# A change to a kernel

A Trainium2 kernel in raw Bass. Each change is traced through the code before it is run; then its result is given, and at the end why.

## The inputs

The reference program's inputs, by name, type and shape:

~~~text
L0_attn_x: float32 [2, 2048, 256]
L0_attn_Wq: float32 [256, 256]
L0_attn_Wk: float32 [256, 256]
L0_attn_Wv: float32 [256, 256]
L0_attn_Wu: float32 [256, 256]
L0_attn_Wo: float32 [256, 256]
L0_ffn_W_r: float32 [256, 256]
L0_ffn_W_k: float32 [256, 256]
L0_ffn_W_v: float32 [256, 256]
L0_ffn_mu_r: float32 [256]
L0_ffn_mu_k: float32 [256]
~~~

## The kernel

This version passes the check below. Parts that the changes do not touch are left out, as marked.

~~~python
from contextlib import ExitStack
import concourse.bass as bass
from concourse import mybir
F32 = mybir.dt.float32
F32R = mybir.dt.float32r
I32 = mybir.dt.int32
ALU = mybir.AluOpType
ACT = mybir.ActivationFunctionType
AX_X = mybir.AxisListType.X
P = 128
D = 256
HALVES = D // P
HEAD = 16
TILES = 4
BLOCK = TILES * P
ROW = TILES * D
BANK = 512
LN_EPS = 1e-5
NORM_EPS = 1e-12
RSQRT_MAGIC = 0x5F3759DF
NEWTON_STEPS = 3
IN_LOOP = 3
WEIGHTS = ("ffn_k", "ffn_r", "ffn_v", "k", "v", "u", "q")
PHASE1_FFN = ("ffn_r", "ffn_v")
PLAIN = ("ffn_r", "ffn_v", "o")
def macaron(nc, x, w_t, mu_r, mu_k, out):
    tokens = x.shape[0]
    batches, seq = 2, tokens // 2
    NB = tokens // BLOCK
    BB = seq // BLOCK
    assert x.shape[1] == D and seq % BLOCK == 0 and NB == batches * BB and BB >= IN_LOOP
    with ExitStack() as ctx:
        def sb(name, shape, dt=F32):
            return ctx.enter_context(nc.sbuf_tensor(name, shape, dt))
        def sem(name):
            return ctx.enter_context(nc.semaphore(name))
        xs = sb("xs", [P, NB * ROW])
        silu_u = sb("silu_u", [P, NB * ROW])
        q_store = sb("q_store", [P, NB * HALVES * BLOCK])
        kv_part = sb("kv_part", [P, NB * D])
        w_raw = silu_u[:, 0:len(WEIGHTS) * HALVES * D].rearrange(
            "p (n c e) -> p n c e", n=len(WEIGHTS), c=HALVES)
        split_both = [n for n in WEIGHTS if n not in PHASE1_FFN]
# ... lines 44 to 62 left out
        xt = sb("xt", [P, HALVES, 1 + BLOCK])
        mix = sb("mix", [P, 2, HALVES, BLOCK])
        mix_k_hi = sb("mix_k_hi", [P, HALVES, BLOCK], F32R)
        mix_k_lo = sb("mix_k_lo", [P, HALVES, BLOCK], F32R)
        act_k = sb("act_k", [P, HALVES, BLOCK])
        gate = sb("gate", [P, 2, BANK])
        x2_hi = sb("x2_hi", [P, HALVES, BLOCK], F32R)
        x2_lo = sb("x2_lo", [P, HALVES, BLOCK], F32R)
        k_tok = kv_bd[:, ROW:2 * ROW].rearrange("p (t d) -> p t d", t=TILES)
        v_tok = sb("v_tok", [P, TILES, D])
        q_blk = sb("q_blk", [P, HALVES * BLOCK])
        heads = ROW // HEAD
        head_ss = sb("head_ss", [P, heads])
        head_rn = sb("head_rn", [P, heads])
        head_y = sb("head_y", [P, heads])
        head_t = sb("head_t", [P, heads])
        head_half = head_t[:].bitcast(I32)
        with ExitStack() as phase1_memory:
            def sb1(name, shape):
                return phase1_memory.enter_context(nc.sbuf_tensor(name, shape, F32R))
            w_ffn1 = [sb1(f"w_ffn1_{part}", [P, HALVES, len(PHASE1_FFN) * D]) for part in ("hi", "lo")]
            mix_r_hi = sb1("mix_r_hi", [P, HALVES, BLOCK])
            mix_r_lo = sb1("mix_r_lo", [P, HALVES, BLOCK])
            act_hi = sb1("act_hi", [P, HALVES, BLOCK])
            act_lo = sb1("act_lo", [P, HALVES, BLOCK])
        w_all = sb("w_plain", [P, len(PLAIN), HALVES, D])
        w_plain = {name: w_all[:, n, :, :] for n, name in enumerate(PLAIN)}
        squares = sb("squares", [P, 2, BANK])
        scale_u = sb("scale_u", [P, ROW])
        gout = sb("gout", [P, TILES, D])
        g_t = sb("g_t", [P, HALVES, BLOCK])
        mix_hi, mix_lo = (mix_k_hi, mix_r_hi), (mix_k_lo, mix_r_lo)
        w_parts = {name: (*w_both, slice(n * D, (n + 1) * D)) for n, name in enumerate(split_both)}
        w_parts |= {name: (*w_ffn1, slice(n * D, (n + 1) * D)) for n, name in enumerate(PHASE1_FFN)}
        ps01 = ctx.enter_context(nc.psum_tensor("ps01", [P, 2, BANK], F32))
        ps23 = ctx.enter_context(nc.psum_tensor("ps23", [P, 2, BANK], F32))
        ps45 = ctx.enter_context(nc.psum_tensor("ps45", [P, 2, BANK], F32))
        ps67 = ctx.enter_context(nc.psum_tensor("ps67", [P, 2, BANK], F32))
        s_x_in = sem("s_x_in")
        s_w_in = [sem(f"s_w_in_{n}") for n in WEIGHTS]
        s_mu_in = sem("s_mu_in")
        s_const = sem("s_const")
        s_plain = sem("s_plain")
        s_zero = sem("s_zero")
        s_keep = sem("s_keep")
        s_w_hi = sem("s_w_hi")
        s_w_lo = sem("s_w_lo")
        s_bn = {k: sem("s_bn" + k) for k in "AB"}
        s_mv = {k: sem("s_mv" + k) for k in "AB"}
        s_pool = {k: sem("s_pool" + k) for k in "AB"}
        s_ln = {k: sem("s_ln" + k) for k in "AB"}
        s_xn = {k: sem("s_xn" + k) for k in "AB"}
        s_t = {k: sem("s_t" + k) for k in "AB"}
        s_xn0 = sem("s_xn0")
        s_halo = sem("s_halo")
        s_xt = sem("s_xt")
        s_prev = sem("s_prev")
        s_mix = sem("s_mix")
        s_mix_hi = [sem(f"s_{rk}hi") for rk in "kr"]
        s_mix_lo = [sem(f"s_{rk}lo") for rk in "kr"]
        s_k = sem("s_k")
        s_r = sem("s_r")
        s_relu_k = sem("s_relu_k")
        s_act_k = sem("s_act_k")
        s_act_hi = sem("s_act_hi")
        s_act_lo = sem("s_act_lo")
        s_gate = sem("s_gate")
        s_f = sem("s_f")
        s_gated = sem("s_gated")
        s_x1 = sem("s_x1")
        s_x2_hi = sem("s_x2_hi")
        s_x2_lo = sem("s_x2_lo")
        s_kv = sem("s_kv")
        s_kv_tok = sem("s_kv_tok")
        s_u = sem("s_u")
        s_sig_u = sem("s_sig_u")
        s_silu = sem("s_silu")
        s_q = sem("s_q")
        s_relu_q = sem("s_relu_q")
        s_kvs = sem("s_kvs")
        s_kv_part = sem("s_kv_part")
        s_sum = sem("s_sum")
        s_kv_first = sem("s_kv_first")
        s_kv_bd = sem("s_kv_bd")
        s_q_back = sem("s_q_back")
        s_o = sem("s_o")
        s_sq = sem("s_sq")
        s_ss = sem("s_ss")
        s_newton = sem("s_newton")
        s_rn = sem("s_rn")
        s_scale_0 = sem("s_scale_0")
        s_scale_1 = sem("s_scale_1")
        s_gout = sem("s_gout")
        s_gt = sem("s_gt")
        s_g = sem("s_g")
        s_wo = sem("s_wo")
        s_x2 = sem("s_x2")
        s_x3 = sem("s_x3")
        s_f_last = sem("s_f_last")
        s_gated_last = sem("s_gated_last")
        s_x3_last = sem("s_x3_last")
        s_out = sem("s_out")
        NEWTON_OPS = 3 + 3 * NEWTON_STEPS - 1
        def row(tile, block, start=0, n=ROW):
            return tile[:, bass.ds(block * ROW + start, n)]
        def scale_half(engine, j, n):
            return engine.tensor_tensor(
                scale_u[:, n * BANK:(n + 1) * BANK].rearrange("p (g e) -> p g e", e=HEAD),
                row(silu_u, j, n * BANK, BANK).rearrange("p (g e) -> p g e", e=HEAD),
                head_rn[:, n * heads // 2:(n + 1) * heads // 2].unsqueeze(2).to_broadcast(
                    [P, heads // 2, HEAD]), ALU.mult)
        block = ctx.enter_context(nc.Block())
        def load_weights(eng, which):
            for n in which:
                eng.dma_start(w_raw[:, n, :, :], w_t[WEIGHTS[n]].rearrange("(c p) e -> p c e", p=P)
                              ).then_inc(s_w_in[n], 16)
        @block.sync
        def _(sp):
            def load_x(b):
                if b > 0:
                    sp.wait_ge(s_x_in, b * 16)
                sp.dma_start(row(xs, b).rearrange("p (t d) -> p t d", t=TILES),
                             x[bass.ds(b * BLOCK, BLOCK), :].rearrange("(t p) d -> p t d", p=P)
                             ).then_inc(s_x_in, 16)
            def load_q(j):
                sp.wait_ge(s_relu_q, (j + 1) * HALVES)
                if j > 0:
                    sp.wait_ge(s_o, j * 2)
                sp.dma_start(q_blk[:], row(q_store, j)).then_inc(s_q_back, 16)
            def load_plain(name):
                sp.dma_start(w_plain[name], w_t[name].rearrange("(c p) e -> p c e", p=P)).then_inc(s_plain, 16)
            def store_x(b):
                sp.wait_ge(s_x3, (b + 1) * 2)
                sp.dma_start(out[bass.ds(b * BLOCK, BLOCK), :].rearrange("(t p) d -> p t d", p=P),
                             row(xs, b).rearrange("p (t d) -> p t d", t=TILES)).then_inc(s_out, 16)
            def store_tile_of_last(t):
                sp.wait_ge(s_x3_last, t + 1)
                sp.dma_start(out[bass.ds((NB - 1) * BLOCK + t * P, P), :],
                             row(xs, NB - 1, t * D, D)).then_inc(s_out, 16)
            load_x(0)
            load_weights(sp, range(2, len(WEIGHTS)))
            for b in range(1, NB):
                load_x(b)
            load_q(0)
            sp.wait_ge(s_f, 2 * NB)
# ... lines 208 to 218 left out
            sp.wait_ge(s_out, 16 * (NB - 1 + TILES))
        @block.gpsimd
        def _(pool):
            nc.gpsimd.memset(ident[:], 0.0).then_inc(s_const, 1)
            nc.gpsimd.memset(head_mask[:], 1.0 / HEAD).then_inc(s_const, 1)
            nc.gpsimd.memset(minus_half[:], -0.5).then_inc(s_const, 1)
            nc.gpsimd.memset(zeros[:], 0.0).then_inc(s_const, 1)
            pool.wait_ge(s_const, 4)
            nc.gpsimd.affine_select(out=ident[:], in_=ident[:], compare_op=ALU.not_equal, fill=1.0, base=0,
                                    pattern=[[-1, P]], channel_multiplier=1).then_inc(s_const, 1)
            by_head = head_mask[:].rearrange("p (h e) -> p h e", e=HEAD)
            nc.gpsimd.affine_select(out=by_head, in_=by_head, compare_op=ALU.is_ge, fill=0.0, base=0,
                                    pattern=[[-HEAD, P // HEAD], [0, HEAD]],
                                    channel_multiplier=1).then_inc(s_const, 1)
            pool.wait_ge(s_const, 6)
            nc.gpsimd.affine_select(out=by_head, in_=by_head, compare_op=ALU.is_ge, fill=0.0, base=HEAD - 1,
                                    pattern=[[HEAD, P // HEAD], [0, HEAD]],
                                    channel_multiplier=-1).then_inc(s_const, 1)
            def ln_scales(kind, n, first=False, second=False):
                pool.wait_ge(s_mv[kind], (n + 1) * TILES)
                nc.gpsimd.tensor_tensor(neg_mean[kind][:], zeros[:], meanvar[kind][:, :, 0],
                                        ALU.subtract).then_inc(s_pool[kind], 1)
                nc.gpsimd.tensor_scalar(var_eps[kind][:], meanvar[kind][:, :, 1], 1.0, LN_EPS,
                                        ALU.mult, ALU.add).then_inc(s_pool[kind], 1)
                pool.wait_ge(s_pool[kind], (n + 1) * 2)
                if not first:
                    pool.wait_ge(s_xn[kind], n * TILES - (2 if kind == "A" else 0))
                    if second:
                        pool.wait_ge(s_xn0, 2)
                nc.gpsimd.tensor_tensor(rstd[kind][:], var_eps[kind][:], minus_half[:],
                                        ALU.pow).then_inc(s_ln[kind], 1)
                pool.wait_ge(s_ln[kind], n * 2 + 1)
                nc.gpsimd.tensor_tensor(shift[kind][:], neg_mean[kind][:], rstd[kind][:],
                                        ALU.mult).then_inc(s_ln[kind], 1)
            def k_low(f, first=False):
                for h in range(HALVES):
                    pool.wait_ge(s_mix_hi[0], f * 2 + h + 1)
                    if not first and h == 0:
                        pool.wait_ge(s_k, f * 2)
                    nc.gpsimd.tensor_tensor(mix_lo[0][:, h, :], mix[:, 0, h, :],
                                            mix_hi[0][:, h, :].bitcast(F32),
                                            ALU.subtract).then_inc(s_mix_lo[0], 1)
            def square_k(f):
                for h in range(HALVES):
                    pool.wait_ge(s_act_hi, f * 2 + h + 1)
                    nc.gpsimd.tensor_tensor(act_k[:, h, :], act_k[:, h, :], act_k[:, h, :],
                                            ALU.mult).then_inc(s_act_k, 1)
            def act_low(f):
                for h in range(HALVES):
                    pool.wait_ge(s_act_k, f * 2 + h + 1)
                    if h == 0:
                        pool.wait_ge(s_f, f * 2)
                    nc.gpsimd.tensor_tensor(act_lo[:, h, :], act_k[:, h, :],
                                            act_hi[:, h, :].bitcast(F32), ALU.subtract).then_inc(s_act_lo, 1)
            def scale_second_gate(j, first=False):
                pool.wait_ge(s_rn, j + 1)
                if not first:
                    pool.wait_ge(s_gout, j * 2)
                scale_half(nc.gpsimd, j, 1).then_inc(s_scale_1, 1)
            def add_ffn2(f, halves=(0, 1)):
                b = f - NB
                for n in halves:
                    pool.wait_ge(s_gated, f * 2 + n + 1)
                    xb = row(xs, b, n * BANK, BANK)
                    nc.gpsimd.tensor_tensor(xb, xb, gate[:, n, :], ALU.add).then_inc(s_x3, 1)
            ln_scales("A", 0, first=True)
            k_low(0, first=True)
            ln_scales("A", 1, second=True)
            k_low(1)
            ln_scales("B", 0, first=True)
            with pool.Fori(1, NB - 1) as i:
                ln_scales("A", i + 1)
                square_k(i)
                act_low(i)
                k_low(i + 1)
                ln_scales("B", i)
            square_k(NB - 1)
            act_low(NB - 1)
            ln_scales("B", NB - 1)
            scale_second_gate(0, first=True)
            ln_scales("A", NB)
            scale_second_gate(1)
            with pool.Fori(2, NB) as j:
                k_low(j + (NB - 2))
                ln_scales("A", j + (NB - 1))
                scale_second_gate(j)
                add_ffn2(j + (NB - 2))
            k_low(2 * NB - 2)
            ln_scales("A", 2 * NB - 1)
            add_ffn2(2 * NB - 2, halves=(0,))
            k_low(2 * NB - 1)
            add_ffn2(2 * NB - 2, halves=(1,))
        @block.scalar
        def _(act):
            load_weights(act, range(2))
            act.dma_start(mu[:, 0, :], mu_k).then_inc(s_mu_in, 16)
            act.dma_start(mu[:, 1, :], mu_r).then_inc(s_mu_in, 16)
            def split_weights(lo, hi):
                for n in range(lo, hi):
                    act.wait_ge(s_w_in[n], 16)
                    w_hi, _, cols = w_parts[WEIGHTS[n]]
                    nc.scalar.activation(w_hi[:, :, cols], w_raw[:, n, :, :], ACT.Identity,
                                         scale=0.5 if WEIGHTS[n] == "ffn_v" else 1.0).then_inc(s_w_hi, 1)
            def normalize(kind, n, b, first=False, tiles=range(TILES)):
                act.wait_ge(s_ln[kind], (n + 1) * 2)
                if not first:
                    act.wait_ge(s_t[kind], n * HALVES)
                for t in tiles:
                    nc.scalar.activation(xn[kind][:, t, :], row(xs, b, t * D, D), ACT.Identity,
                                         bias=shift[kind][:, t:t + 1],
                                         scale=rstd[kind][:, t:t + 1]).then_inc(s_xn[kind], 1)
            def previous(f, rk, h):
                act.wait_ge(s_xt, f * 2 + h + 1)
                nc.scalar.activation(mix[:, rk, h, :], xt[:, h, 0:BLOCK], ACT.Copy,
                                     scale=one_mu[:, rk, h:h + 1]).then_inc(s_prev, 1)
            def keep_last(f):
                act.wait_ge(s_mix, f * 4)
                nc.scalar.activation(xt[:, :, 0:1], xt[:, :, BLOCK:BLOCK + 1], ACT.Copy,
                                     scale=keep[:, bass.ds(f, 1)]).then_inc(s_halo, 1)
            def previous_k(f, h, ps=ps23, first=False):
                if h == 0 and first:
                    act.wait_ge(s_keep, 4)
                elif h == 0:
                    act.wait_ge(s_halo, f * 1)
                    act.wait_ge(s_mix_lo[0], f * 2)
                act.wait_ge(s_t["A"], f * 2 + h + 1)
                nc.scalar.activation(xt[:, h, 1:1 + BLOCK], ps[:, h, :], ACT.Identity).then_inc(s_xt, 1)
                previous(f, 0, h)
            def previous_r(f, s_used=None):
                if s_used is not None:
                    act.wait_ge(s_used, f * 2)
                for h in range(HALVES):
                    previous(f, 1, h)
            def mix_high(f, rk, first=False):
                if not first:
                    act.wait_ge((s_k, s_r)[rk], f * 2)
                for h in range(HALVES):
                    act.wait_ge(s_mix, f * 4 + rk * 2 + h + 1)
                    nc.scalar.activation(mix_hi[rk][:, h, :], mix[:, rk, h, :],
                                         ACT.Identity).then_inc(s_mix_hi[rk], 1)
            def relu_k(f, h, s_relu_used=None, s_high_used=None):
                act.wait_ge(s_k, f * 2 + h + 1)
                if s_relu_used is not None:
                    act.wait_ge(s_relu_used, f * 2)
                nc.scalar.activation(act_k[:, h, :], ps23[:, h, :], ACT.Relu).then_inc(s_relu_k, 1)
                act.wait_ge(s_relu_k, f * 2 + h + 1)
                if s_high_used is not None:
                    act.wait_ge(s_high_used, f * 2)
                nc.scalar.activation(act_hi[:, h, :], act_k[:, h, :], ACT.Square).then_inc(s_act_hi, 1)
            def activate_k_plain(f):
                act.wait_ge(s_f, f * 2)
                for h in range(HALVES):
                    act.wait_ge(s_k, f * 2 + h + 1)
                    nc.scalar.activation(act_k[:, h, :], ps23[:, h, :], ACT.Relu).then_inc(s_relu_k, 1)
                    act.wait_ge(s_relu_k, f * 2 + h + 1)
                    nc.scalar.activation(act_k[:, h, :], act_k[:, h, :], ACT.Square).then_inc(s_act_k, 1)
            def sigmoid_r(f, n, s_added=None, added=0):
                act.wait_ge(s_r, f * 2 + n + 1)
                if s_added is not None and n == 0:
                    act.wait_ge(s_added, added)
                nc.scalar.activation(gate[:, n, :], ps45[:, n, :], ACT.Sigmoid).then_inc(s_gate, 1)
            def x2_high(a, ps=ps01, first=False):
                for h in range(HALVES):
                    act.wait_ge(s_t["B"], a * 2 + h + 1)
                    if not first and h == 0:
                        act.wait_ge(s_q, a * 2)
                    nc.scalar.activation(x2_hi[:, h, :], ps[:, h, :], ACT.Identity).then_inc(s_x2_hi, 1)
            def sigmoid_u(a, first=False):
                for n in range(2):
                    act.wait_ge(s_u, a * 2 + n + 1)
                    if first and n == 0:
                        act.wait_ge(s_w_lo, len(WEIGHTS))
                    nc.scalar.activation(row(silu_u, a, n * BANK, BANK), ps01[:, n, :], ACT.Sigmoid).then_inc(s_sig_u, 1)
            def relu_q(a):
                for h in range(HALVES):
                    act.wait_ge(s_q, a * 2 + h + 1)
                    nc.scalar.activation(row(q_store, a, h * BLOCK, BLOCK), ps67[:, h, :],
                                         ACT.Relu).then_inc(s_relu_q, 1)
            def square_heads(j, ps=ps67, first=False):
                for n in range(2):
                    act.wait_ge(s_o, j * 2 + n + 1)
                    if not first and n == 0:
                        act.wait_ge(s_ss, j * 2)
                    nc.scalar.activation(squares[:, n, :], ps[:, n, :], ACT.Square,
                                         scale=float(HEAD) ** -0.5).then_inc(s_sq, 1)
            def copy_g(j, ps=ps01, first=False):
                for h in range(HALVES):
                    act.wait_ge(s_gt, j * 2 + h + 1)
                    if not first and h == 0:
                        act.wait_ge(s_wo, j * 2)
                    nc.scalar.activation(g_t[:, h, :], ps[:, h, :], ACT.Identity).then_inc(s_g, 1)
            act.wait_ge(s_zero, 1)
            nc.scalar.activation(wait_here[:, 4:5], wait_here[:, 4:5], ACT.Sigmoid)
            split_weights(0, 2)
            normalize("A", 0, 0, first=True, tiles=(0, 1))
            previous_k(0, 0, first=True)
            previous_k(0, 1)
            mix_high(0, 0, first=True)
            previous_r(0)
            split_weights(2, 3)
            mix_high(0, 1, first=True)
            relu_k(0, 0)
            relu_k(0, 1)
            normalize("A", 1, 1)
            sigmoid_r(0, 0)
            sigmoid_r(0, 1)
            keep_last(1)
            previous_k(1, 0)
            previous_k(1, 1)
            previous_r(1, s_mix_lo[1])
            mix_high(1, 0)
            mix_high(1, 1)
            split_weights(3, len(WEIGHTS))
            normalize("B", 0, 0, first=True)
            def phase1(i, first=False):
                relu_k(i, 0, s_act_lo, s_f)
                x2_high(i - 1, first=first)
                relu_k(i, 1)
                sigmoid_r(i, 0, s_x1, i * 2)
                sigmoid_r(i, 1)
                keep_last(i + 1)
                normalize("A", i + 1, i + 1)
                previous_k(i + 1, 0)
                previous_k(i + 1, 1)
                previous_r(i + 1, s_mix_lo[1])
# ... lines 444 to 447 left out
                relu_q(i - 1)
            phase1(1, first=True)
            with act.Fori(2, NB - 1) as i:
                phase1(i)
# ... lines 452 to 455 left out
            sigmoid_r(NB - 1, 1)
            square_heads(0, ps23, first=True)
            sigmoid_u(NB - 2)
            normalize("B", NB - 1, NB - 1)
            relu_q(NB - 2)
            x2_high(NB - 1, ps45)
            copy_g(0, ps23, first=True)
            sigmoid_u(NB - 1)
            square_heads(1, ps23)
# ... lines 465 to 473 left out
            def phase2(j, s_added, added, last=False):
                activate_k_plain(j + (NB - 2))
                sigmoid_r(j + (NB - 2), 0, s_added, added)
                keep_last(j + (NB - 1))
                normalize("A", j + (NB - 1), j - 1)
                sigmoid_r(j + (NB - 2), 1)
                previous_k(j + (NB - 1), 0)
                copy_g(j)
                previous_k(j + (NB - 1), 1)
                mix_high(j + (NB - 1), 0)
                previous_r(j + (NB - 1), s_r)
                if not last:
                    square_heads(j + 1)
            phase2(2, s_x1, 2 * NB)
            with act.Fori(3, NB - 1) as j:
                phase2(j, s_x3, (j - 2) * 2)
            phase2(NB - 1, s_x3, 2 * (NB - 3), last=True)
            activate_k_plain(2 * NB - 2)
            sigmoid_r(2 * NB - 2, 0, s_x3, 2 * (NB - 2))
# ... lines 493 to 503 left out
        def _(dve):
            nc.vector.memset(wait_here[:, 4:5], 0.0).then_inc(s_zero, 1)
            nc.vector.memset(keep[:], 1.0).then_inc(s_keep, 1)
            nc.vector.memset(xt[:, :, 0:1], 0.0).then_inc(s_keep, 1)
            dve.wait_ge(s_keep, 2)
            nc.vector.memset(keep[:, 0:2 * NB:BB], 0.0).then_inc(s_keep, 1)
            def split_weights(lo, hi):
                for n in range(lo, hi):
                    dve.wait_ge(s_w_hi, n + 1)
                    w_hi, w_lo, cols = w_parts[WEIGHTS[n]]
                    nc.vector.scalar_tensor_tensor(
                        out=w_lo[:, :, cols], in0=w_raw[:, n, :, :],
                        scalar=0.5 if WEIGHTS[n] == "ffn_v" else 1.0,
                        in1=w_hi[:, :, cols].bitcast(F32), op0=ALU.mult, op1=ALU.subtract).then_inc(s_w_lo, 1)
            def ln_stats(kind, n, b, first=False):
# ... lines 519 to 522 left out
                for t in range(TILES):
                    nc.vector.bn_stats(stats[kind][:, t, :], row(xs, b, t * D, D)).then_inc(s_bn[kind], 1)
                if not first:
                    dve.wait_ge(s_ln[kind], n * 2)
# ... lines 527 to 530 left out
            def mix_current(rk, f):
                for h in range(HALVES):
                    dve.wait_ge(s_prev, f * 4 + rk * 2 + h + 1)
                    m = mix[:, rk, h, :]
                    nc.vector.scalar_tensor_tensor(out=m, in0=xt[:, h, 1:1 + BLOCK], scalar=mu[:, rk, h:h + 1],
                                                   in1=m, op0=ALU.mult, op1=ALU.add).then_inc(s_mix, 1)
            def r_low(f, first=False):
                if not first:
                    dve.wait_ge(s_r, f * 2)
                for h in range(HALVES):
                    dve.wait_ge(s_mix_hi[1], f * 2 + h + 1)
                    nc.vector.tensor_tensor(mix_lo[1][:, h, :], mix[:, 1, h, :],
                                            mix_hi[1][:, h, :].bitcast(F32),
                                            ALU.subtract).then_inc(s_mix_lo[1], 1)
            def gate_ffn(f, n):
                dve.wait_ge(s_f, f * 2 + n + 1)
                dve.wait_ge(s_gate, f * 2 + n + 1)
                nc.vector.tensor_tensor(gate[:, n, :], ps45[:, n, :], gate[:, n, :], ALU.mult).then_inc(s_gated, 1)
            def gate_half(ps, gated):
                return nc.vector.scalar_tensor_tensor(out=gated, in0=ps, scalar=0.5, in1=gated,
                                                      op0=ALU.mult, op1=ALU.mult)
            def gate_ffn2(f, n):
                dve.wait_ge(s_f, f * 2 + n + 1)
                dve.wait_ge(s_gate, f * 2 + n + 1)
                gate_half(ps45[:, n, :], gate[:, n, :]).then_inc(s_gated, 1)
            def finish_last():
                for t in range(TILES):
                    cols = slice(t % 2 * D, (t % 2 + 1) * D)
                    dve.wait_ge(s_f_last, t + 1)
                    dve.wait_ge(s_gate, (2 * NB - 1) * 2 + t // 2 + 1)
                    gated = gate[:, t // 2, cols]
                    gate_half((ps45, ps01)[t % 2][:, t // 2, 0:D], gated).then_inc(s_gated_last, 1)
                    dve.wait_ge(s_gated_last, t + 1)
                    xb = row(xs, NB - 1, t * D, D)
                    nc.vector.tensor_tensor(xb, xb, gated, ALU.add).then_inc(s_x3_last, 1)
            def add_ffn1(f):
                for n in range(2):
                    dve.wait_ge(s_gated, f * 2 + n + 1)
                    xb = row(xs, f, n * BANK, BANK)
                    nc.vector.tensor_tensor(xb, xb, gate[:, n, :], ALU.add).then_inc(s_x1, 1)
            def x2_low(a, ps=ps01):
                for h in range(HALVES):
                    dve.wait_ge(s_x2_hi, a * 2 + h + 1)
                    nc.vector.tensor_tensor(x2_lo[:, h, :], ps[:, h, :], x2_hi[:, h, :].bitcast(F32),
                                            ALU.subtract).then_inc(s_x2_lo, 1)
            def keep_kv(a, first=False):
                for t in range(TILES):
                    dve.wait_ge(s_kv, a * TILES + t + 1)
                    if not first and t == 0:
                        dve.wait_ge(s_kvs, a * 1)
                    nc.vector.tensor_copy(v_tok[:, t, :], ps67[:, t % 2, D:2 * D]).then_inc(s_kv_tok, 1)
                    nc.vector.tensor_scalar(k_tok[:, t, :], ps67[:, t % 2, 0:D], 0.0, None,
                                            ALU.max).then_inc(s_kv_tok, 1)
            def silu(a, n):
                dve.wait_ge(s_sig_u, a * 2 + n + 1)
                su = row(silu_u, a, n * BANK, BANK)
                nc.vector.tensor_tensor(su, ps01[:, n, :], su, ALU.mult).then_inc(s_silu, 1)
            def keep_kv_part(a):
                dve.wait_ge(s_kvs, a + 1)
                nc.vector.tensor_copy(kv_part[:, bass.ds(a * D, D)], ps01[:, 0, 0:D]).then_inc(s_kv_part, 1)
            def sum_kv(batch, blocks):
                first = batch * BB
                total = kv_part[:, first * D:(first + 1) * D]
                dve.wait_ge(s_kv_part, first + blocks[-1] + 1)
                for n in blocks:
                    if n > 1:
                        dve.wait_ge(s_sum, batch * (BB - 1) + n - 1)
                    part = kv_part[:, (first + n) * D:(first + n + 1) * D]
                    nc.vector.tensor_tensor(total, total, part, ALU.add).then_inc(s_sum, 1)
            def diagonal_kv(batch, dst):
                return nc.vector.tensor_tensor(
                    dst.rearrange("p (h e) -> p h e", h=HALVES),
                    kv_part[:, batch * BB * D:(batch * BB + 1) * D].rearrange("p (h e) -> p h e", h=HALVES),
                    head_mask[:].unsqueeze(1).to_broadcast([P, HALVES, P]), ALU.mult)
            def keep_kv_of_first():
                dve.wait_ge(s_sum, BB - 1)
                dve.wait_ge(s_const, 7)
                diagonal_kv(0, kv_first[:]).then_inc(s_kv_first, 1)
            def place_kv():
                dve.wait_ge(s_sum, 2 * (BB - 1))
                dve.wait_ge(s_t["B"], 2 * NB)
                dve.wait_ge(s_kvs, NB)
                for j in range(IN_LOOP, NB):
                    diagonal_kv(j // BB, kv_bd[:, j * D:(j + 1) * D]).then_inc(s_kv_bd, 1)
            def add_attention(j, ps=ps01):
                for n in range(2):
                    dve.wait_ge(s_wo, j * 2 + n + 1)
                    xb = row(xs, j, n * BANK, BANK)
                    nc.vector.tensor_tensor(xb, xb, ps[:, n, :], ALU.add).then_inc(s_x2, 1)
            def head_norms(j, first=False):
                for n in range(2):
                    dve.wait_ge(s_sq, j * 2 + n + 1)
                    nc.vector.tensor_reduce(head_ss[:, n * heads // 2:(n + 1) * heads // 2],
                                            squares[:, n, :].rearrange("p (g e) -> p g e", e=HEAD),
                                            AX_X, ALU.add).then_inc(s_ss, 1)
                dve.wait_ge(s_ss, (j + 1) * 2)
                step = [0]
                def then(ins):
                    step[0] += 1
                    ins.then_inc(s_newton, 1)
                    dve.wait_ge(s_newton, j * NEWTON_OPS + step[0])
                then(nc.vector.tensor_scalar(head_ss[:], head_ss[:], NORM_EPS ** 2, None, ALU.max))
                then(nc.vector.tensor_scalar(head_half, head_ss[:].bitcast(I32), 1, None,
                                             ALU.arith_shift_right))
                then(nc.vector.tensor_scalar(head_y[:].bitcast(I32), head_half, -1.0, float(RSQRT_MAGIC),
                                             ALU.mult, ALU.add))
                if not first:
                    dve.wait_ge(s_scale_1, j * 1)
                for n in range(NEWTON_STEPS):
                    last = n == NEWTON_STEPS - 1
                    then(nc.vector.tensor_tensor(head_t[:], head_y[:], head_y[:], ALU.mult))
                    then(nc.vector.scalar_tensor_tensor(out=head_t[:], in0=head_t[:], scalar=-0.5,
                                                        in1=head_ss[:], op0=ALU.mult, op1=ALU.mult))
                    y = nc.vector.scalar_tensor_tensor(out=head_rn[:] if last else head_y[:], in0=head_t[:],
                                                       scalar=1.5, in1=head_y[:], op0=ALU.add, op1=ALU.mult)
                    if last:
                        y.then_inc(s_rn, 1)
                    else:
                        then(y)
                assert step[0] == NEWTON_OPS
            def gate_heads(j, ps=ps67, first=False):
                dve.wait_ge(s_rn, j + 1)
                if not first:
                    dve.wait_ge(s_gout, j * 2)
                scale_half(nc.vector, j, 0).then_inc(s_scale_0, 1)
                if not first:
                    dve.wait_ge(s_gt, j * 2)
                for n in range(2):
                    dve.wait_ge((s_scale_0, s_scale_1)[n], j + 1)
                    nc.vector.tensor_tensor(gout[:, 2 * n:2 * n + 2, :],
                                            ps[:, n, :].rearrange("p (t d) -> p t d", t=2),
                                            scale_u[:, n * BANK:(n + 1) * BANK].rearrange("p (t d) -> p t d", t=2),
                                            ALU.mult).then_inc(s_gout, 1)
            def stats_of_input(f, first=False):
                dve.wait_ge(s_x_in, (f + 1) * 16)
                ln_stats("A", f, f, first=first)
            def stats_of_x1(a, first=False):
                dve.wait_ge(s_x1, (a + 1) * 2)
                ln_stats("B", a, a, first=first)
            def stats_of_x2(f, b):
                dve.wait_ge(s_x2, (b + 1) * 2)
                ln_stats("A", f, b)
            def square_first_k():
                for h in range(HALVES):
                    dve.wait_ge(s_act_hi, h + 1)
                    nc.vector.tensor_tensor(act_k[:, h, :], act_k[:, h, :], act_k[:, h, :],
                                            ALU.mult).then_inc(s_act_k, 1)
                    dve.wait_ge(s_act_k, h + 1)
                    nc.vector.tensor_tensor(act_lo[:, h, :], act_k[:, h, :], act_hi[:, h, :].bitcast(F32),
                                            ALU.subtract).then_inc(s_act_lo, 1)
            stats_of_input(0, first=True)
            dve.wait_ge(s_ln["A"], 2)
            for t in (2, 3):
                nc.vector.tensor_scalar(xn["A"][:, t, :], row(xs, 0, t * D, D), rstd["A"][:, t:t + 1],
                                        shift["A"][:, t:t + 1], ALU.mult, ALU.add).then_inc(s_xn0, 1)
            dve.wait_ge(s_mu_in, 32)
            nc.vector.tensor_scalar(one_mu[:], mu[:], -1.0, 1.0, ALU.mult, ALU.add).then_inc(s_keep, 1)
            split_weights(0, 2)
            mix_current(0, 0)
            stats_of_input(1)
            mix_current(1, 0)
            r_low(0, first=True)
            split_weights(2, 3)
            square_first_k()
            mix_current(0, 1)
            gate_ffn(0, 0)
            gate_ffn(0, 1)
            add_ffn1(0)
            mix_current(1, 1)
            stats_of_x1(0, first=True)
            r_low(1)
            split_weights(3, len(WEIGHTS))
            def phase1(i, first=False):
                stats_of_input(i + 1)
                x2_low(i - 1)
                keep_kv(i - 1, first=first)
                mix_current(0, i + 1)
                gate_ffn(i, 0)
                gate_ffn(i, 1)
                add_ffn1(i)
                silu(i - 1, 0)
                stats_of_x1(i)
                mix_current(1, i + 1)
                silu(i - 1, 1)
                r_low(i + 1)
                keep_kv_part(i - 1)
            phase1(1, first=True)
            with dve.Fori(2, NB - 1) as i:
                phase1(i)
            sum_kv(0, range(1, BB))
            keep_kv_of_first()
            x2_low(NB - 2)
            keep_kv(NB - 2)
            gate_ffn(NB - 1, 0)
            gate_ffn(NB - 1, 1)
            add_ffn1(NB - 1)
            stats_of_x1(NB - 1)
            silu(NB - 2, 0)
            silu(NB - 2, 1)
            head_norms(0, first=True)
            x2_low(NB - 1, ps45)
            keep_kv_part(NB - 2)
            gate_heads(0, ps23, first=True)
            keep_kv(NB - 1)
            sum_kv(1, range(1, BB - 1))
            silu(NB - 1, 0)
            silu(NB - 1, 1)
            add_attention(0, ps45)
            stats_of_x2(NB, 0)
            head_norms(1)
            keep_kv_part(NB - 1)
            gate_heads(1, ps23)
            def phase2(j, first=False):
                mix_current(0, j + (NB - 2))
                mix_current(1, j + (NB - 2))
                if first:
                    sum_kv(1, range(BB - 1, BB))
                    place_kv()
                add_attention(j - 1)
                stats_of_x2(j + (NB - 1), j - 1)
                head_norms(j)
                gate_heads(j)
                gate_ffn2(j + (NB - 2), 0)
                gate_ffn2(j + (NB - 2), 1)
            phase2(2, first=True)
            with dve.Fori(3, NB) as j:
                phase2(j)
            mix_current(0, 2 * NB - 2)
            mix_current(1, 2 * NB - 2)
            add_attention(NB - 1)
            stats_of_x2(2 * NB - 1, NB - 1)
            gate_ffn2(2 * NB - 2, 0)
            mix_current(0, 2 * NB - 1)
            gate_ffn2(2 * NB - 2, 1)
            mix_current(1, 2 * NB - 1)
            finish_last()
        @block.tensor
        def _(pe):
            def product(dst, a_hi, a_lo, b_hi, b_lo, start, stop):
                nc.tensor.matmul(dst, a_hi, b_hi, start=start, stop=False)
                nc.tensor.matmul(dst, a_hi, b_lo, start=False, stop=False)
                return nc.tensor.matmul(dst, a_lo, b_hi, start=False, stop=stop)
            def weight(name, c, start=0, n=D):
                w_hi, w_lo, cols = w_parts[name]
                cols = slice(cols.start + start, cols.start + start + n)
                return w_hi[:, c, cols], w_lo[:, c, cols]
            def token_rows(hi, lo, c, t):
                cols = slice(t * P, (t + 1) * P)
                return hi[:, c, cols], lo[:, c, cols]
            def to_features(kind, n, ps, first=False):
                for h in range(HALVES):
                    for t in range(TILES):
                        if h == 0 and kind == "A":
                            if first and t >= 2:
                                pe.wait_ge(s_xn0, t - 1)
                            else:
                                pe.wait_ge(s_xn[kind], t + 1 if first else n * TILES + t - 1)
                        elif h == 0:
                            pe.wait_ge(s_xn[kind], n * TILES + t + 1)
# ... lines 790 to 792 left out
            def transpose_a(f, first=False):
                if not first:
                    pe.wait_ge(s_relu_k, f * 2)
                to_features("A", f, ps23, first=first)
            def ffn_k(f):
                for m in range(HALVES):
                    for c in range(HALVES):
                        if m == 0:
                            pe.wait_ge(s_mix_hi[0], f * 2 + c + 1)
                            pe.wait_ge(s_mix_lo[0], f * 2 + c + 1)
                        last = product(ps23[:, m, :], *weight("ffn_k", c, m * P, P),
                                       mix_hi[0][:, c, :], mix_lo[0][:, c, :], c == 0, c == HALVES - 1)
                    last.then_inc(s_k, 1)
            def by_tiles(ps, hi, lo, name, s_done, s_free=None, free=0, tiles=range(TILES)):
                for t in tiles:
                    if t % 2 == 0 and s_free is not None:
                        pe.wait_ge(s_free, free + t // 2)
                    for c in range(HALVES):
                        last = product(ps[:, t // 2, (t % 2) * D:(t % 2 + 1) * D], *token_rows(hi, lo, c, t),
                                       *weight(name, c), c == 0, c == HALVES - 1)
                    if t % 2:
                        last.then_inc(s_done, 1)
            def by_tiles_plain(ps, operand, name, s_done, s_free=None, free=0, tiles=range(TILES)):
                for t in tiles:
                    if t % 2 == 0 and s_free is not None:
                        pe.wait_ge(s_free, free + t // 2)
                    for c in range(HALVES):
                        last = nc.tensor.matmul(ps[:, t // 2, (t % 2) * D:(t % 2 + 1) * D],
                                                operand[:, c, t * P:(t + 1) * P], w_plain[name][:, c, :],
                                                start=(c == 0), stop=(c == HALVES - 1))
                    if t % 2:
                        last.then_inc(s_done, 1)
            def ffn_r_plain(f):
                pe.wait_ge(s_mix, f * 4 + 4)
                pe.wait_ge(s_gated, f * 2)
                by_tiles_plain(ps45, mix[:, 1, :, :], "ffn_r", s_r)
            def ffn_v_plain(f, tiles=range(TILES)):
                if 0 in tiles:
                    pe.wait_ge(s_act_k, f * 2 + 2)
                by_tiles_plain(ps45, act_k, "ffn_v", s_f, s_gate, f * 2 + 1, tiles)
            def ffn_r(f, first=False, tiles=range(TILES)):
                if 0 in tiles:
                    pe.wait_ge(s_mix_hi[1], f * 2 + 2)
                    pe.wait_ge(s_mix_lo[1], f * 2 + 2)
                    if not first:
                        pe.wait_ge(s_gated, f * 2)
                by_tiles(ps45, mix_hi[1], mix_lo[1], "ffn_r", s_r, tiles=tiles)
            def ffn_v(f):
                pe.wait_ge(s_act_hi, f * 2 + 2)
                pe.wait_ge(s_act_lo, f * 2 + 2)
                by_tiles(ps45, act_hi, act_lo, "ffn_v", s_f, s_gate, f * 2 + 1)
            def wait_ps01(a):
                pe.wait_ge(s_kv_part, a * 1)
                pe.wait_ge(s_silu, a * 2)
            def transpose_b(a, first=False):
                if not first:
                    wait_ps01(a)
                to_features("B", a, ps01)
            def kv_of_tokens(a, first=False):
                if not first:
# ... lines 853 to 863 left out
            def u_of_tokens(a):
                by_tiles(ps01, x2_hi, x2_lo, "u", s_u)
            def q_of_tokens(a):
                pe.wait_ge(s_kv_tok, a * 8 + 8)
                for m in range(HALVES):
                    for c in range(HALVES):
                        last = product(ps67[:, m, :], *weight("q", c, m * P, P),
                                       x2_hi[:, c, :], x2_lo[:, c, :], c == 0, c == HALVES - 1)
                    last.then_inc(s_q, 1)
            def sum_kv_of_block(a):
                pe.wait_ge(s_kv_tok, a * 8 + 8)
                pe.wait_ge(s_silu, a * 2 + 1)
                for h in range(HALVES):
                    half = slice(h * P, (h + 1) * P)
                    for t in range(TILES):
                        last = nc.tensor.matmul(ps01[:, 0, half], k_tok[:, t, half], v_tok[:, t, half],
                                                start=(t == 0), stop=(t == TILES - 1))
                last.then_inc(s_kvs, 1)
            def attend(j, ps, kv, at):
                pe.wait_ge(s_q_back, (j + 1) * 16)
                for t in range(TILES):
                    for h in range(HALVES):
                        last = nc.tensor.matmul(
                            ps[:, t // 2, (t % 2) * D + h * P:(t % 2) * D + (h + 1) * P],
                            q_blk[:, h * BLOCK + t * P:h * BLOCK + (t + 1) * P],
                            kv[:, bass.ds(at + h * P, P)], start=True, stop=True)
                    if t % 2:
                        last.then_inc(s_o, 1)
            def transpose_g(j, ps=ps01):
                for n in range(2):
                    pe.wait_ge(s_gout, j * 2 + n + 1)
                    for h in range(HALVES):
                        for t in (2 * n, 2 * n + 1):
                            last = nc.tensor.transpose(ps[:, h, t * P:(t + 1) * P],
                                                       gout[:, t, h * P:(h + 1) * P], ident[:])
                        if n == 1:
                            last.then_inc(s_gt, 1)
            def project_out(j, ps=ps01):
                pe.wait_ge(s_g, j * 2 + 2)
                by_tiles_plain(ps, g_t, "o", s_wo)
            def keep_clock_up(n):
                for _ in range(n):
                    nc.tensor.transpose(ps67[:, 0, 0:P], ident[:], ident[:])
            pe.wait_ge(s_const, 7)
            keep_clock_up(28)
            transpose_a(0, first=True)
            keep_clock_up(38)
            pe.wait_ge(s_w_lo, 2)
            ffn_k(0)
            ffn_r(0, first=True)
            transpose_a(1)
            pe.wait_ge(s_w_lo, 3)
            ffn_v(0)
            keep_clock_up(20)
            def phase1(i, first=False):
# ... lines 919 to 929 left out
                sum_kv_of_block(i - 1)
            phase1(1, first=True)
            with pe.Fori(2, NB - 1) as i:
                phase1(i)
# ... lines 934 to 964 left out
            def phase2(j, last=False):
                ffn_k(j + (NB - 2))
                ffn_r_plain(j + (NB - 2))
                ffn_v_plain(j + (NB - 2), tiles=(0, 1))
                transpose_a(j + (NB - 1))
                ffn_v_plain(j + (NB - 2), tiles=(2, 3))
                pe.wait_ge(s_x2, j * 2)
                transpose_g(j)
                if not last:
                    pe.wait_ge(s_kv_bd, NB - IN_LOOP)
                    attend(j + 1, ps67, kv_bd, (j + 1) * D)
                project_out(j)
            with pe.Fori(2, NB - 1) as j:
                phase2(j)
            phase2(NB - 1, last=True)
            ffn_k(2 * NB - 2)
            ffn_r_plain(2 * NB - 2)
# ... lines 982 to 989 left out
            for t in range(TILES):
                if t % 2 == 0:
                    pe.wait_ge(s_gate, (2 * NB - 1) * 2 + t // 2 + 1)
                for c in range(HALVES):
                    last = nc.tensor.matmul((ps45, ps01)[t % 2][:, t // 2, 0:D], act_k[:, c, t * P:(t + 1) * P],
                                            w_plain["ffn_v"][:, c, :], start=(c == 0), stop=(c == HALVES - 1))
                last.then_inc(s_f_last, 1)
_W = {"ffn_k": "L0_ffn_W_k", "ffn_r": "L0_ffn_W_r", "ffn_v": "L0_ffn_W_v", "k": "L0_attn_Wk",
      "v": "L0_attn_Wv", "u": "L0_attn_Wu", "q": "L0_attn_Wq", "o": "L0_attn_Wo"}
def kernel(**inputs):
# ... lines 1000 to 1009 left out
    def dram(name):
        return nc.dram_tensor(name, arrays[name].shape, F32, kind="ExternalInput").ap()
    out = nc.dram_tensor("out_dram", arrays["x_dram"].shape, F32, kind="ExternalOutput").ap()
# ... lines 1013 to 1017 left out
~~~

## The check

Each version is built for the chip and then run in the instruction-level simulator with its race detector on. The run must end, and the outputs must be finite and agree with the reference within bounds. A version can fail by a data race, a semaphore race, a deadlock, NaN or inf, wrong values, a read of memory that it has not written, or a refusal by the build. The simulator fills memory that was never written with NaN and refuses most reads of bytes that still belong to an earlier tile. The race detector takes semaphore waits and drains, with what follows from them, as order. Queue order serves between TensorE's matmuls and transposes, except in the row-tile case below; on another engine it does not order a compute instruction's write after an earlier compute instruction's read, whatever the distance. It also counts as data races, when nothing orders them, two engines on one PSUM bank and 32-partition quadrant, reads included; two matmuls from different row tiles of one tiling mode into one bank and quadrant; and two Pool instructions in which different Q7 cores both read or both write the same 16 partitions, the cores being counted from each operand's start partition. A wait on an engine's compute instruction covers its earlier compute instructions. Most reads of SBUF or PSUM bytes last written under another tensor's name are refused, padding included.

## Change 1, to the kernel above

~~~diff
--- before.py
+++ after.py
@@ -148,6 +148,7 @@
         s_o = sem("s_o")
         s_sq = sem("s_sq")
         s_ss = sem("s_ss")
+        s_fold = sem("s_fold")
         s_newton = sem("s_newton")
         s_rn = sem("s_rn")
         s_scale_0 = sem("s_scale_0")
@@ -162,6 +163,7 @@
         s_gated_last = sem("s_gated_last")
         s_x3_last = sem("s_x3_last")
         s_out = sem("s_out")
+        FOLDS = HEAD.bit_length() - 1
         NEWTON_OPS = 3 + 3 * NEWTON_STEPS - 1
         def row(tile, block, start=0, n=ROW):
             return tile[:, bass.ds(block * ROW + start, n)]
@@ -270,6 +272,17 @@
                         pool.wait_ge(s_f, f * 2)
                     nc.gpsimd.tensor_tensor(act_lo[:, h, :], act_k[:, h, :],
                                             act_hi[:, h, :].bitcast(F32), ALU.subtract).then_inc(s_act_lo, 1)
+            def sum_heads(j):
+                pool.wait_ge(s_sq, j * 2 + 1)
+                pool.wait_ge(s_rn, j * 1)
+                sq = squares[:, 0, :].rearrange("p (g e) -> p g e", e=HEAD)
+                for step in range(FOLDS):
+                    width = HEAD >> (step + 1)
+                    if step > 0:
+                        pool.wait_ge(s_fold, (j - 2) * FOLDS + step)
+                    to = sq[:, :, 0:width] if width > 1 else head_ss[:, 0:heads // 2].unsqueeze(2)
+                    nc.gpsimd.tensor_tensor(to, sq[:, :, 0:width], sq[:, :, width:2 * width],
+                                            ALU.add).then_inc(s_fold, 1)
             def scale_second_gate(j, first=False):
                 pool.wait_ge(s_rn, j + 1)
                 if not first:
@@ -300,6 +313,7 @@
             scale_second_gate(1)
             with pool.Fori(2, NB) as j:
                 k_low(j + (NB - 2))
+                sum_heads(j)
                 ln_scales("A", j + (NB - 1))
                 scale_second_gate(j)
                 add_ffn2(j + (NB - 2))
@@ -398,7 +412,7 @@
                 for n in range(2):
                     act.wait_ge(s_o, j * 2 + n + 1)
                     if not first and n == 0:
-                        act.wait_ge(s_ss, j * 2)
+                        act.wait_ge(s_rn, j * 1)
                     nc.scalar.activation(squares[:, n, :], ps[:, n, :], ACT.Square,
                                          scale=float(HEAD) ** -0.5).then_inc(s_sq, 1)
             def copy_g(j, ps=ps01, first=False):
@@ -617,13 +631,18 @@
                     dve.wait_ge(s_wo, j * 2 + n + 1)
                     xb = row(xs, j, n * BANK, BANK)
                     nc.vector.tensor_tensor(xb, xb, ps[:, n, :], ALU.add).then_inc(s_x2, 1)
-            def head_norms(j, first=False):
-                for n in range(2):
+            def sum_heads(j, halves=(1,)):
+                for n in halves:
                     dve.wait_ge(s_sq, j * 2 + n + 1)
                     nc.vector.tensor_reduce(head_ss[:, n * heads // 2:(n + 1) * heads // 2],
                                             squares[:, n, :].rearrange("p (g e) -> p g e", e=HEAD),
                                             AX_X, ALU.add).then_inc(s_ss, 1)
-                dve.wait_ge(s_ss, (j + 1) * 2)
+            def head_norms(j, first=False, early=False):
+                if early:
+                    dve.wait_ge(s_ss, (j + 1) * 2)
+                else:
+                    dve.wait_ge(s_ss, j + 3)
+                    dve.wait_ge(s_fold, (j - 1) * FOLDS)
                 step = [0]
                 def then(ins):
                     step[0] += 1
@@ -727,7 +746,8 @@
             stats_of_x1(NB - 1)
             silu(NB - 2, 0)
             silu(NB - 2, 1)
-            head_norms(0, first=True)
+            sum_heads(0, halves=(0, 1))
+            head_norms(0, first=True, early=True)
             x2_low(NB - 1, ps45)
             keep_kv_part(NB - 2)
             gate_heads(0, ps23, first=True)
@@ -737,7 +757,8 @@
             silu(NB - 1, 1)
             add_attention(0, ps45)
             stats_of_x2(NB, 0)
-            head_norms(1)
+            sum_heads(1, halves=(0, 1))
+            head_norms(1, early=True)
             keep_kv_part(NB - 1)
             gate_heads(1, ps23)
             def phase2(j, first=False):
~~~

### Trace

1. Inventory, in the diff's order.
 - New semaphore `s_fold`.
 - New constant `FOLDS = HEAD.bit_length() - 1`; HEAD is 16 = 0b10000, so FOLDS = 4.
 - Pool gains `sum_heads(j)`, which touches `squares[:, 0, :]`, `head_ss[:, 0:heads // 2]`, `s_sq`, `s_rn` and `s_fold`.
 - The Pool loop over j in 2..NB-1 calls it after `k_low(j + (NB - 2))`.
 - Activation's `square_heads` waits on `s_rn >= j` in place of `s_ss >= j * 2`.
 - Vector's `head_norms` is split: a new `sum_heads(j, halves=(1,))` holds the reductions, and `head_norms(j, first, early)` keeps the Newton part with two kinds of waits.
 - The two calls before the loop become `sum_heads(0, halves=(0, 1))` with `head_norms(0, first=True, early=True)`, and the same pair for 1.
 - The last hunk ends at the `def phase2(j, first=False):` context line. No hunk touches the body of Vector's `phase2`.

2. Pool fold, shapes. heads = ROW // HEAD = 1024 / 16 = 64, so `squares[:, 0, :]` viewed by head is [128, 32, 16].
 - Step 0: width 8, columns 0:8 = 0:8 + 8:16.
 - Step 1: width 4. Step 2: width 2.
 - Step 3: width 1, destination `head_ss[:, 0:32].unsqueeze(2)`, shape [128, 32, 1], matching both inputs.
 All operands are fp32 in SBUF, none in PSUM, so the Trainium skill's rule that GpSimd cannot touch PSUM is kept. The output at each of steps 0 to 2 coincides exactly with the first input and is disjoint from the second. The shapes are sound.

3. Are the folds ordered among themselves? For j = 2, steps 1, 2 and 3 wait for `s_fold` 1, 2 and 3. For j = 3 they wait for 5, 6 and 7, after 4 increments from the trip before. The value `(j - 2) * FOLDS + step` agrees. Step 0 of trip j = 3 waits on `s_sq >= 7` and `s_rn >= 3`, values that concern the new squares and the consumed norms.

4. Does Pool overwrite `head_ss` while Vector still reads it? For j = 2, Pool waits `s_rn >= 2`. The second `s_rn` increment is on the last Newton operation of `head_norms(1)`, which follows all its reads of `head_ss`. A wait on an engine's compute instruction covers its earlier compute instructions, so this write is ordered after them.

5. Does Activation overwrite `squares` too early? `square_heads(2)` sits in left-out lines, or is implied by them; its own wait is `s_rn >= 2`. The readers of `squares` for j = 1 are the two reductions of `sum_heads(1, halves=(0, 1))`. They precede the Newton work on Vector, which additionally waits `s_ss >= 4`. Ordered. For j = 3 the wait is `s_rn >= 3`. That would need `head_norms(3 - 1)` to complete, which makes the increments of that trip worth counting.

6. Vector before the loop, with counts.
 - `sum_heads(0, halves=(0, 1))`: two reductions, `s_ss` = 2. `head_norms(0, early=True)` waits `(0 + 1) * 2` = 2 and is met. `s_rn` = 1.
 - `sum_heads(1, halves=(0, 1))`: `s_ss` = 4. `head_norms(1, early=True)` waits 4 and is met. `s_scale_1 >= 1` comes from `scale_second_gate(0, first=True)`, which needs only `s_rn >= 1`. `s_rn` = 2.

7. Vector in `phase2(2, first=True)`. The printed body is `mix_current` twice, `sum_kv`, `place_kv`, `add_attention(1)`, `stats_of_x2(NB + 1, 1)`, then `head_norms(2)` with `early` at its default False. The waits are:
 - `dve.wait_ge(s_ss, j + 3)`, that is s_ss >= 5;
 - `dve.wait_ge(s_fold, (j - 1) * FOLDS)`, that is s_fold >= 4.
 Four folds from Pool's trip j = 2 meet the second. Who supplies the fifth `s_ss`? The increment `.then_inc(s_ss, 1)` stands only in Vector's `sum_heads`. Its calls are the two in step 6, four increments in all. The value `j + 3` counts 4 plus one reduction per loop trip (5 at j = 2, NB + 2 at j = NB - 1), so it presumes a `sum_heads(j)` in each trip with the default `halves=(1,)`. The body of Vector's `phase2` is printed whole and the diff does not alter it; that call is absent.

8. Could left-out lines supply it? The gaps in Vector's block are inside `ln_stats` only. Those lines predate the change, and `ln_stats` runs from the very first call. In the passing version `head_norms(0)` to `head_norms(1)` needed exact `s_ss` values 2 and 4 from its own reductions, and `square_heads` relied on them. Other engines' gaps lie in places where `s_ss` was only waited on. The printed lines leave `s_ss` at 4.

9. What follows at the stall. Vector stands at `s_ss >= 5`. Pool runs `sum_heads(2)` and `ln_scales("A", NB + 1)` (its statistics were issued before the stall), then `scale_second_gate(2)` waits `s_rn >= 3` without end. Activation's `phase2(2)` ends at best in `square_heads(3)`, waiting for `s_rn >= 3`; `copy_g(2)` already needs `s_gt` from `transpose_g(2)`, which needs `s_gout` >= 5, issued by Vector's `gate_heads(2)`. TensorE stops in `transpose_g(2)`. No queue can move. NB >= 6 from `BB >= IN_LOOP`, so trip 2 always exists.

10. Does anything fail earlier? The added accesses executed before the stall are Pool's first four folds. They read `squares[:, 0, :]` after `s_sq >= 5`, which is the first half of `square_heads(2)`. Activation's second half writes `squares[:, 1, :]`, disjoint columns. The skipped half-1 reduction would have caused a wrong or stale `head_ss[:, 32:64]`, but the Newton steps that would read it lie behind the unmet wait. No new race is met before the stall.

11. Weighing. The single fault found is certain on every schedule: Vector's `head_norms(2)` waits for `s_ss` 5, while only 4 increments exist. The fold on Pool and the moved waits hold up otherwise. The forecast is a deadlock, seen first at Vector's trip j = 2.

Verdict before the run: it deadlocks (chance of passing: 3 in 100).

### Result

The version deadlocked.

~~~text
DeadlockException: Deadlock detected!
simulate(): machine quiescent with 13 timeline(s) still parked — deadlock:
  The program has branches, so an instruction said to be still to come may never run.
  Core 0: DVE is stuck at I-1688 (EventSemaphore, just before kernel.py:651): s_ss (Sem163) is 4 and must be >= 5. Everything found on this core that adds to it has run; DVE I-1614 (TensorReduce, kernel.py:637) is the last in program order.
  Core 0: ACT is stuck at I-844 (EventSemaphore, just before kernel.py:423): s_gt (Sem170) is 4 and must be >= 5. PE I-2979 (Matmult, kernel.py:918) would add 1, but comes 6 instructions after I-2971, where PE is stuck; 3 more instructions would add to it.
  Core 0: PE is stuck at I-2971 (Matmult, kernel.py:918): s_gout (Sem169) is 4 and must be >= 5. DVE I-1718 (TensorTensor, kernel.py:679) would add 1, but comes 17 instructions after I-1688, where DVE is stuck; 3 more instructions would add to it.
  Core 0: SP is stuck at I-88 (DMACopy, kernel.py:198): s_x3 (Sem174) is 0 and must be >= 2. PL I-339 (TensorTensor, kernel.py:296) would add 1, but comes 4 instructions after I-328, where PL is stuck; 3 more instructions would add to it.
  Core 0: PL is stuck at I-328 
~~~

## Trying a fix

Step 7 holds. DVE's I-1688 is `dve.wait_ge(s_ss, j + 3)` at j = 2: `s_ss` is 4 and must be >= 5, with TensorReduce I-1614 its last adder. Each `phase2` trip needs Vector's `sum_heads(j)` before `head_norms(j)`. ACT, PE, SP and PL are stuck downstream; the message is cut at PL.

~~~diff
--- before.py
+++ after.py
@@ -770,4 +770,5 @@
                 add_attention(j - 1)
                 stats_of_x2(j + (NB - 1), j - 1)
+                sum_heads(j)
                 head_norms(j)
                 gate_heads(j)
~~~

One reduction per trip raises `s_ss` to `j + 3` and fills `head_ss[:, 32:64]`, disjoint from Pool's folds. The Newton waits cover earlier reads of that half. Activation's rewrite of `squares` waits for `s_rn`, which follows both this reduction and, through `s_fold`, Pool's folds. The remaining risk is a fault past the old stall: the new loop trips have not run, and left-out lines place `square_heads(2)`. Counts and order look sound, so a pass is likely. Chance of passing: 92 in 100.

The patched version passed the check.

The run confirms that one Vector reduction per trip supplies the missing `s_ss`, and that the later trips of the loop meet the check; the patched version was not run on a chip. It cures the fault and gives up no part of the change: Pool keeps the fold and Vector its wait on `s_fold`. The printed code shows no other place with the same slip.

## Why change 1 failed

The deciding rule comes from the code: a wait above every increment that can ever arrive never ends. A chip would hang too (not run); the Trainium skill's page on debugging hangs lists unsatisfiable semaphore waits as a cause.

Before the change the reductions stood inside `head_norms`, so each call supplied two increments ahead of its own wait for `(j + 1) * 2`. The body of `phase2` was protected by that placement.

The trace in hindsight. The forecast was right. Step 7 decided it, with the four increments counted in step 6. Recounted, both numbers hold.

Step 9 is false where it says Activation's `phase2(2)` "ends at best in `square_heads(3)`". `copy_g(2)` comes earlier in that body and holds it, as its next clause implies and the message confirms.

Step 8 guessed about the left-out lines of other engines; the message settles that no further increment was found. Its claim that the old waits needed exact values of `s_ss` is false: `wait_ge` is met by any value at or above the one asked for. Step 5 partly rested on the unprinted place of `square_heads(2)`. The fold's ordering in steps 3 and 4 is argued from printed waits; the first run could not test it past the first trip, and the patched version passed with the later trips included.

To carry over. When work is split out of a helper into a new function, find what still does that work for every remaining call of the old one, loop bodies outside the diff included, and count the increments against each rewritten wait, for the first loop trip and for the later ones.
